# A raw Bass kernel for the recurrent layer: per-step weighted sum of x, sigmoid, and product with W2, over five hand-synchronised engines

A Trainium2 kernel in raw Bass, reviewed for correctness before it was run.

## The reference

~~~python
import numpy as np
import jax
import jax.numpy as jnp
def _softmax(x, axis=-1):
    return jax.nn.softmax(x, axis=axis)
def _gelu(x):
    return jax.nn.gelu(x, approximate=True)
def _silu(x):
    return jax.nn.silu(x)
def _sigmoid(x):
    return jax.nn.sigmoid(x)
def _layernorm(x, axis=-1, eps=1e-05):
    m = jnp.mean(x, axis=axis, keepdims=True)
    v = jnp.var(x, axis=axis, keepdims=True)
    return (x - m) / jnp.sqrt(v + eps)
def _scatter_add(tgt, idx, src, axis=0):
    return tgt.at[idx].add(src)
def _segment_sum(src, seg, n):
    return jax.ops.segment_sum(src, seg, n)
kernel_name = 'mk_rec_standalone_d1_rec_r8_17ae1a'
def setup_inputs(seed: int=0):
    np.random.seed(seed)
    _w = jnp.asarray
    def _rec_inputs():
        import jax
        import jax.numpy as jnp
        _rk = jax.random.key(seed)
        r_x = -0.000104943 + 0.999951 * jax.random.normal(jax.random.fold_in(_rk, 1), (1024, 24, 1024), jnp.float32)
        return r_x
    r_x = _rec_inputs()
    def _L0_rec_setup():
        import jax, jax.numpy as jnp
        import numpy as np
        B = 1024
        T = 24
        S = 1024
        key = jax.random.key(seed)
        k1, k2, k3, k4, k5 = jax.random.split(key, 5)
        x = jax.random.normal(k1, (B, T, S), dtype=jnp.float32)
        W1 = jax.random.normal(k2, (S, T), dtype=jnp.float32) * (1.0 / np.sqrt(T))
        b1 = jax.random.normal(k3, (S,), dtype=jnp.float32) * 0.01
        W2 = jax.random.normal(k4, (S, S), dtype=jnp.float32) * (1.0 / np.sqrt(S))
        b2 = jax.random.normal(k5, (S,), dtype=jnp.float32) * 0.01
        return {'x': x, 'W1': W1, 'b1': b1, 'W2': W2, 'b2': b2}
    _L0_rec_all = _L0_rec_setup()
    _L0_rec_in = {k: v for k, v in _L0_rec_all.items() if k in ('W1', 'b1', 'W2', 'b2')}
    del _L0_rec_all
    return {'r_x': r_x, 'L0_rec_W1': _L0_rec_in['W1'], 'L0_rec_b1': _L0_rec_in['b1'], 'L0_rec_W2': _L0_rec_in['W2'], 'L0_rec_b2': _L0_rec_in['b2']}
def reference(r_x, L0_rec_W1, L0_rec_b1, L0_rec_W2, L0_rec_b2):
    import jax
    import jax.numpy as jnp
    def _L0_rec_ref(x, W1, b1, W2, b2):
        import jax, jax.numpy as jnp
        import numpy as np
        B = 1024
        T = 24
        S = 1024
        h = jax.nn.sigmoid(jnp.einsum('bts,st->bs', x, W1) + b1)
        return h @ W2.T + b2
    y = _L0_rec_ref(r_x, L0_rec_W1, L0_rec_b1, L0_rec_W2, L0_rec_b2)
    return y
_drawn_inputs = setup_inputs
def setup_inputs(seed=0):
    import zlib
    import numpy as np
    out = dict(_drawn_inputs(seed))
    spreads = {}
    factors = {'L0_rec_b1': 8.0, 'L0_rec_b2': 3.149}
    for name, (base, spread) in spreads.items():
        noise = np.random.default_rng([zlib.crc32(name.encode()), seed]).standard_normal(out[name].shape)
        drawn = base * np.exp(spread * noise) if base else spread * noise
        out[name] = jnp.asarray(drawn.astype(out[name].dtype))
    for name, factor in factors.items():
        out[name] = (out[name] * factor).astype(out[name].dtype)
    return out
~~~

## The kernel

A first version; none has passed the check yet.

The kernel computes `sigmoid(einsum(x, W1) + b1) @ W2.T + b2` in fp32 over eight blocks, each of 512 batch rows and 256 columns of S. The tensor engine transposes x units into six PSUM banks, and the vector engine folds each unit into `acc` with a per-partition W1 scalar. The scalar engine applies the sigmoid and evacuates the products, while the GPSIMD engine accumulates them into `y`, which starts as b2. The last block is reordered by column chunk, so that the first half of its product overlaps the second half's sum and only eight short matmuls remain at the end.

~~~python
from contextlib import ExitStack
import concourse.bass as bass
from concourse import mybir
F32 = mybir.dt.float32
ALU = mybir.AluOpType
ACT = mybir.ActivationFunctionType
P = 128
BANK = 512
def rec_kernel(nc, x, W1, b1, W2, b2, out):
    B, T, S = x.shape
    O = W2.shape[0]
    JT = BANK // P
    GROUPS = B // BANK
    CW = 2
    SC = S // P
    QB = SC // CW
    BLOCKS = GROUPS * QB
    SLOTS = 6
    TS = T // SLOTS
    UPS = TS * CW
    UNITS = SLOTS * UPS
    XBANKS = 6
    OH = O // BANK
    OUTS = JT * OH
    OT = O // P
    STAGES = 4
    YS = GROUPS * JT - 1
    LAST = BLOCKS - 1
    assert B % BANK == 0 and T % SLOTS == 0 and S % (CW * P) == 0 and UNITS % XBANKS == 0 and OH == 2
    x_v = x.rearrange("(j p) t s -> j p t s", p=P)
    out_v = out.rearrange("(g j p) o -> g p j o", p=P, j=JT)
    w2_v = W2.rearrange("(h j p) s -> h p j s", p=P, j=JT)
    with ExitStack() as ctx:
        def sb(name, shape):
            return ctx.enter_context(nc.sbuf_tensor(name, shape, F32))
        def sem(name):
            return ctx.enter_context(nc.semaphore(name))
        ring = sb("ring", [P, SLOTS, JT, TS * CW * P])
        w2t = sb("w2t", [P, SC, O])
        y = sb("y", [P, GROUPS * JT, O])
        acc = sb("acc", [P, CW, BANK])
        h = sb("h", [P, CW, BANK])
        stage = sb("stage", [P, STAGES, BANK])
        w1 = sb("w1", [P, SC * T])
        b1row = sb("b1row", [SC, P])
        b1col = sb("b1col", [P, SC])
        ident = sb("ident", [P, P])
        bank = [ctx.enter_context(nc.psum_tensor(f"bank{n}", [P, BANK], F32)) for n in range(8)]
        x_loaded = [sem(f"x_loaded{r}") for r in range(SLOTS)]
        w2_loaded = [sem(f"w2_loaded{n}") for n in range(OH)]
        w1_loaded = sem("w1_loaded")
        b1_loaded = sem("b1_loaded")
        b2_loaded = sem("b2_loaded")
        ident_zeroed = sem("ident_zeroed")
        ident_ready = sem("ident_ready")
        b1_turned = sem("b1_turned")
        b1_ready = sem("b1_ready")
        w2_turned = sem("w2_turned")
        w2_copied = sem("w2_copied")
        unit_turned = sem("unit_turned")
        unit_added = sem("unit_added")
        h_ready = sem("h_ready")
        out_summed = sem("out_summed")
        out_staged = sem("out_staged")
        y_written = sem("y_written")
        y_final = sem("y_final")
        group_stored = sem("group_stored")
        stored = sem("stored")
        block = ctx.enter_context(nc.Block())
        def unit_of(blk_last, r, k):
            if not blk_last:
                t, c = divmod(k, CW)
                return r * TS + t, c, (t * CW + c) * P
            c, r3 = divmod(r, SLOTS // CW)
            return r3 * UPS + k, c, k * P
        @block.sync
        def _(sp):
            def load(i, r, last=False):
                for j in range(JT):
                    tile = (i // QB) * JT + j
                    if last:
                        c, r3 = divmod(r, SLOTS // CW)
                        src = x_v[tile, :, r3 * UPS:(r3 + 1) * UPS,
                                  ((i % QB) * CW + c) * P:((i % QB) * CW + c + 1) * P]
                        dst = ring[:, r, j, :].rearrange("p (t s) -> p t s", s=P)
                    else:
                        src = x_v[tile, :, r * TS:(r + 1) * TS, bass.ds((i % QB) * (CW * P), CW * P)]
                        dst = ring[:, r, j, :].rearrange("p (t s) -> p t s", s=CW * P)
                    sp.dma_start(dst, src).then_inc(x_loaded[r], 16)
            for n in range(OH):
                sp.dma_start(ring[:, SLOTS - OH + n, :, 0:S], w2_v[n]).then_inc(w2_loaded[n], 16)
            for r in range(SLOTS):
                if r >= SLOTS - OH:
                    sp.wait_ge(w2_turned, SC * (r - SLOTS + OH + 1))
                load(0, r)
            with sp.Fori(1, LAST) as i:
                for r in range(SLOTS):
                    sp.wait_ge(unit_turned, ((i - 1) * SLOTS + r + 1) * UPS)
                    load(i, r)
            for r in range(SLOTS):
                sp.wait_ge(unit_turned, ((LAST - 1) * SLOTS + r + 1) * UPS)
                load(LAST, r, last=True)
            for n in range(OUTS):
                sp.wait_ge(y_final, n + 1)
                j, oh = divmod(n, OH)
                sp.dma_start(out_v[GROUPS - 1][:, j, oh * BANK:(oh + 1) * BANK],
                             y[:, (GROUPS - 1) * JT + j, oh * BANK:(oh + 1) * BANK]).then_inc(stored, 16)
            sp.wait_ge(stored, 16 * OUTS)
            sp.wait_ge(group_stored, 16 * (GROUPS - 1))
        @block.tensor
        def _(pe):
            def turn_slot(i, r, last=False, between=()):
                pe.wait_ge(x_loaded[r], (i + 1) * (16 * JT))
                for k in range(UPS):
                    u = r * UPS + k
                    _, _, col = unit_of(last, r, k)
                    if not isinstance(i, int) or i > 0 or u >= XBANKS:
                        pe.wait_ge(unit_added, i * UNITS + u + 1 - XBANKS)
                    elif u < XBANKS:
                        pe.wait_ge(w2_copied, OH * SC - 8 + u + 1)
                    for j in range(JT):
                        mm = pe.transpose(bank[u % XBANKS][:, j * P:(j + 1) * P],
                                          ring[:, r, j, col:col + P], ident[:, :])
                    mm.then_inc(unit_turned, 1)
                    for n, c0, c1 in between.get(u, ()) if between else ():
                        product(i, n, c0, c1, last)
            def product(i, n, c0, c1, last):
                j, oh = divmod(n % OUTS, OH)
                src = LAST if n >= OUTS else i - 1
                seq = (i - 1) * OUTS + n
                if n % OUTS == 0:
                    pe.wait_ge(h_ready, src * CW + c1)
                if n >= 2:
                    pe.wait_ge(out_staged, seq - 1)
                for c in range(c0, c1):
                    mm = pe.matmul(bank[XBANKS + n % 2][:, :], h[:, c, j * P:(j + 1) * P],
                                   w2t[:, (src % QB) * CW + c, oh * BANK:(oh + 1) * BANK],
                                   start=(c == c0), stop=(c == c1 - 1))
                mm.then_inc(out_summed, 1)
            pe.wait_ge(ident_ready, 1)
            pe.wait_ge(b1_loaded, 16)
            pe.transpose(bank[7][:, 0:SC], b1row[:, :], ident[0:SC, 0:SC]).then_inc(b1_turned, 1)
            for n in range(OH):
                pe.wait_ge(w2_loaded[n], 16)
                for c in range(SC):
                    m = n * SC + c
                    if m == 7:
                        pe.wait_ge(b1_ready, 1)
                    if m >= 8:
                        pe.wait_ge(w2_copied, m - 7)
                    for j in range(JT):
                        mm = pe.transpose(bank[m % 8][:, j * P:(j + 1) * P],
                                          ring[:, SLOTS - OH + n, j, c * P:(c + 1) * P], ident[:, :])
                    mm.then_inc(w2_turned, 1)
            pe.wait_ge(w2_copied, OH * SC)
            for r in range(SLOTS):
                turn_slot(0, r)
            spread = {XBANKS + 5 * n: [(n, 0, CW)] for n in range(OUTS)}
            with pe.Fori(1, LAST) as i:
                for r in range(SLOTS):
                    turn_slot(i, r, between=spread)
            spread = {XBANKS + 3 * n: [(n, 0, CW)] for n in range(OUTS)}
            for n in range(OUTS):
                spread[UNITS // CW + XBANKS + 1 + 2 * n] = [(OUTS + n, 0, 1)]
            for r in range(SLOTS):
                turn_slot(LAST, r, last=True, between=spread)
            pe.wait_ge(h_ready, CW * BLOCKS)
            for n in range(OUTS):
                j, oh = divmod(n, OH)
                if n < XBANKS:
                    pe.wait_ge(unit_added, BLOCKS * UNITS - XBANKS + n + 1)
                else:
                    pe.wait_ge(out_staged, BLOCKS * OUTS - OUTS + n + 1)
                pe.matmul(bank[n][:, :], h[:, CW - 1, j * P:(j + 1) * P],
                          w2t[:, SC - 1, oh * BANK:(oh + 1) * BANK],
                          start=True, stop=True).then_inc(out_summed, 1)
        @block.vector
        def _(dve):
            def add_slot(i, r, last=False):
                for k in range(UPS):
                    u = r * UPS + k
                    t, c, _ = unit_of(last, r, k)
                    wcol = w1[:, bass.ds(((i % QB) * CW + c) * T + t, 1)]
                    dve.wait_ge(unit_turned, i * UNITS + u + 1)
                    if t == 0:
                        if not isinstance(i, int) or i > 0:
                            dve.wait_ge(h_ready, (i - 1) * CW + c + 1)
                        nc.vector.tensor_scalar(acc[:, c, :], bank[u % XBANKS][:, :], wcol, None,
                                                ALU.mult).then_inc(unit_added, 1)
                    else:
                        dve.wait_ge(unit_added, i * UNITS + u - (0 if last else 1))
                        nc.vector.scalar_tensor_tensor(out=acc[:, c, :], in0=bank[u % XBANKS][:, :], scalar=wcol,
                                                       in1=acc[:, c, :], op0=ALU.mult,
                                                       op1=ALU.add).then_inc(unit_added, 1)
            dve.wait_ge(w1_loaded, 16)
            for r in range(SLOTS):
                add_slot(0, r)
            with dve.Fori(1, LAST) as i:
                for r in range(SLOTS):
                    add_slot(i, r)
            for r in range(SLOTS):
                add_slot(LAST, r, last=True)
            for n in range(OUTS):
                j, oh = divmod(n, OH)
                dve.wait_ge(out_summed, (LAST + 1) * OUTS + n + 1)
                dve.wait_ge(y_written, YS + LAST * OUTS + n + 1)
                piece = y[:, (GROUPS - 1) * JT + j, oh * BANK:(oh + 1) * BANK]
                nc.vector.tensor_tensor(piece, bank[n][:, :], piece, ALU.add).then_inc(y_final, 1)
        @block.scalar
        def _(act):
            act.dma_start(w1[:, :].rearrange("p (c t) -> p c t", t=T), W1.rearrange("(c p) t -> p c t", p=P)).then_inc(w1_loaded, 16)
            act.dma_start(b1row[:, :], b1.rearrange("(c p) -> c p", p=P)).then_inc(b1_loaded, 16)
            act.dma_start(y[:, 0, :], b2.rearrange("(a o) -> a o", a=1).to_broadcast([P, O])).then_inc(b2_loaded, 16)
            act.wait_ge(b1_turned, 1)
            nc.scalar.copy(b1col[:, :], bank[7][:, 0:SC]).then_inc(b1_ready, 1)
            for m in range(OH * SC):
                n, c = divmod(m, SC)
                act.wait_ge(w2_turned, m + 1)
                nc.scalar.copy(w2t[:, c, n * BANK:(n + 1) * BANK], bank[m % 8][:, :]).then_inc(w2_copied, 1)
            act.wait_ge(b1_ready, 1)
            def sigmoid(i, c, done):
                act.wait_ge(unit_added, done)
                nc.scalar.activation(h[:, c, :], acc[:, c, :], ACT.Sigmoid,
                                     bias=b1col[:, bass.ds((i % QB) * CW + c, 1)]).then_inc(h_ready, 1)
            def copy_piece(seq, n):
                act.wait_ge(out_summed, seq + 1)
                act.wait_ge(y_written, YS + seq - STAGES + 1)
                nc.scalar.copy(stage[:, n % STAGES, :], bank[XBANKS + n % 2][:, :]).then_inc(out_staged, 1)
            for c in range(CW):
                sigmoid(0, c, UNITS - CW + c + 1)
            with act.Fori(1, LAST) as i:
                for n in range(OUTS):
                    copy_piece((i - 1) * OUTS + n, n)
                for c in range(CW):
                    sigmoid(i, c, i * UNITS + UNITS - CW + c + 1)
            for n in range(OUTS):
                copy_piece((LAST - 1) * OUTS + n, n)
            sigmoid(LAST, 0, LAST * UNITS + UNITS // CW)
            for n in range(OUTS):
                copy_piece(LAST * OUTS + n, n)
            sigmoid(LAST, 1, BLOCKS * UNITS)
        @block.gpsimd
        def _(pool):
            nc.gpsimd.memset(ident[:, :], 0.0).then_inc(ident_zeroed, 1)
            pool.wait_ge(ident_zeroed, 1)
            nc.gpsimd.affine_select(out=ident[:, :], in_=ident[:, :], compare_op=ALU.not_equal, fill=1.0, base=0,
                                    pattern=[[-1, P]], channel_multiplier=1).then_inc(ident_ready, 1)
            pool.wait_ge(b2_loaded, 16)
            for k in range(1, GROUPS * JT):
                nc.gpsimd.tensor_copy(y[:, k, :], y[:, 0, :]).then_inc(y_written, 1)
            pool.wait_ge(y_written, YS)
            def add_piece(g, seq, n):
                j, oh = divmod(n, OH)
                piece = y[:, g * JT + j, oh * BANK:(oh + 1) * BANK]
                pool.wait_ge(out_staged, seq + 1)
                pool.wait_ge(y_written, YS + seq - OUTS + 1)
                nc.gpsimd.tensor_tensor(piece, stage[:, n % STAGES, :], piece, ALU.add).then_inc(y_written, 1)
            for g in range(GROUPS - 1):
                with pool.Fori(g * QB, (g + 1) * QB) as m:
                    for n in range(OUTS):
                        add_piece(g, m * OUTS + n, n)
                pool.wait_ge(y_written, YS + (g + 1) * QB * OUTS)
                pool.dma_start(out_v[g], y[:, g * JT:(g + 1) * JT, :]).then_inc(group_stored, 16)
            with pool.Fori((GROUPS - 1) * QB, LAST) as m:
                for n in range(OUTS):
                    add_piece(GROUPS - 1, m * OUTS + n, n)
            for n in range(OUTS):
                add_piece(GROUPS - 1, LAST * OUTS + n, n)
_INS = ["r_x", "L0_rec_W1", "L0_rec_b1", "L0_rec_W2", "L0_rec_b2"]
def kernel(**inputs):
    import numpy as np
    import concourse.bacc as bacc
    from concourse.bass_utils import run_bass_kernel_spmd as run
    nc = bacc.Bacc("TRN2", target_bir_lowering=False, num_devices=1)
    arrays, args = {}, []
    for name in _INS:
        a = np.ascontiguousarray(inputs[name])
        arrays[f"in_{name}"] = a
        args.append(nc.dram_tensor(f"in_{name}", a.shape, mybir.dt.from_np(a.dtype), kind="ExternalInput").ap())
    b, s = inputs["r_x"].shape[0], inputs["L0_rec_W2"].shape[0]
    args.append(nc.dram_tensor("out_y", (b, s), F32, kind="ExternalOutput").ap())
    rec_kernel(nc, *args)
    r = run(nc, [arrays], core_ids=[0])
    return r.results[0]["out_y"]
~~~

## The check

The check is the build for the chip, then a run in the instruction-level simulator with its race detector on. The run must end, and the outputs must be finite and agree with the reference within bounds. The ways it can end:

A. it passes
B. a data race: two accesses to the same memory (SBUF, PSUM or DRAM) that nothing orders, a PSUM bank conflict among them
C. a semaphore race: a wait that different increments can meet, or an increment or clear that is not ordered with a wait and can change what the wait sees
D. deadlock or hang: instructions wait on each other for ever, whether the build finds the cycle, the simulator stops, or the run times out
E. NaN or inf turns up in an output or on the way
F. wrong values: finite, but they differ from the reference by more than the check allows
G. a read of memory that was never written or still holds another tile's data, or an access out of bounds
H. the build refuses the kernel: no space, an operand or instruction that the hardware rules do not allow, or a check of the builder such as low-precision accumulation
I. the chip stops the program with an error

## The review, before the run

The constants are QB=4, BLOCKS=8, LAST=7, UPS=8, UNITS=48, OUTS=8 and YS=7. SBUF takes about 178 KiB per partition, of which ring is 96 and w2t and y are 32 each. PSUM is exactly eight banks.

**ring.** SP refills slot r after `((i - 1) * SLOTS + r + 1) * UPS` turns, which is exactly the end of that slot in block i-1. PE waits for `(i + 1) * (16 * JT)`, so all four DMAs must land, and no later load of that slot can start before PE has passed this wait. W2 borrows slots 4 and 5, and x enters them after `w2_turned` 8 and 16. Safe.

**Banks 0–5.** Bank `u % XBANKS` was last used by global unit G-6, and the wait is for G-5 additions. 48 is a multiple of 6, so this holds across blocks. At the start PE waits for all 16 `w2_copied`. Bank 7's early b1 use is closed by `b1_ready` before m=7.

**Banks 6–7.** For n>=2, `out_staged >= seq - 1` proves that the copy of seq-2 is done. For n=0 and 1 there is no such wait. The cover is `h_ready >= 2*i`: `sigmoid(i-1, 1)` stands after the copies of pieces 6 and 7 in the ScalarE program. The Trainium skill's PSUM page calls the ScalarE queue strict FIFO, so completion of the sigmoid implies those copies. This cross-engine handover on ScalarE rests on program order instead of its own counter.

**acc.** In ordinary blocks the previous writer is u-2, and the wait is for `i*48 + u - 1`. In the last block it is u-1, and the wait is for `i*48 + u`. The t=0 overwrite waits for the sigmoid that read the same chunk. Sigmoid thresholds are 47 and 48 in ordinary blocks, and 24 and 48 in the last; each matches that chunk's final unit.

**h.** Before any sigmoid overwrites h, ScalarE has passed `out_summed` for all eight products of the preceding block. `sigmoid(LAST, 1)` runs after `out_summed` 64, when no product reads the old chunk 1.

**stage and y.** Stage slot reuse needs `y_written` = seq+4, which is 7+(seq-4)+1. The first four waits ask for 4 to 7, which the seven b2 copies supply. A piece's earlier add is seq-8, counted at seq, and that is the wait. Group 0 is stored after 39. The final VectorE adds wait for 64+n, the count of the last GPSIMD add on that piece.

**Tail.** The last block's products sit at u=6..27 (step 3) and u=31..45 (step 2), with no key collision. Their seqs are 48–55 and 56–63. Final matmuls wait for `unit_added` 379+n on banks 0–5, and for `out_staged` 63 and 64 on banks 6–7. VectorE waits for `out_summed` 65+n. `stored` reaches 128 and `group_stored` 16.

**Deadlock.** Product 0 of block i comes after unit 6. It needs sigmoids of block i-1, which need only block i-1 units and products already issued. In the last block, product 8 at u=31 needs chunk 0 complete at unit 23 and product 7 from u=27. No cycle.

**Layouts.** Normal columns `(t * CW + c) * P` match the `[t, 256]` load; the last block's `k * P` matches `[8, 128]`. The W1 column, b1 column and w2t chunk indices agree with `i % QB`. The final matmuls use chunk 7. Each x or W2 transpose fills a quarter of a bank, the b1 copy reads only the `0:SC` columns that its transpose wrote, and each group starts cleanly, so no unwritten memory is read. VectorE never takes two PSUM inputs, and GPSIMD never touches PSUM.

**Numerics.** Everything is fp32, with short sums and a bounded sigmoid.

The least trusted places are the n=0 and 1 handover of banks 6 and 7, and the builder's handling of loop-register operands. The latter include `i // QB`, `wcol` and the bias as pointer scalars at register offsets, and register-valued waits. No arithmetic fault was found in either.

Chances: A 0.69, B 0.09, C 0.03, D 0.03, E 0.01, F 0.04, G 0.02, H 0.08, I 0.01.

Forecast: A

## The result

The version passed the check.

## Why

The version passed: it was built, the run ended, the race detector reported nothing, and the values agreed with the reference. No earlier try and no run with a line left out is shown. The orderings below are therefore read from the code, and every "would have" is not run.

**Banks 6 and 7, products 0 and 1.** `if n >= 2:` leaves these two without a wait on `out_staged`. In the loop, products 0 and 1 follow the previous block's pieces 6 and 7 into these banks. Product 7 of that block only waited for pieces up to 5 to be copied.

The cover is `pe.wait_ge(h_ready, src * CW + c1)`. For trip i it asks for 2i, which `sigmoid(i-1, 1)` supplies. In the ScalarE program that sigmoid stands after the `copy_piece` calls for pieces 6 and 7. The Trainium skill's PSUM page calls that queue strict FIFO. Had the sigmoids stood just before the copies of pieces 6 and 7, `h_ready` would have proved nothing about those two copies, and a product could have overwritten a sum not yet copied.

**The last block.** Its products of block 6 follow units 6, 9, …, 27. The first products of its own chunk 0 follow units 31, 33, …, 45. On PE, product 7 stands before product 8.

Product 8 waits for `h_ready` 15, from `sigmoid(LAST, 0)`. That sigmoid stands after the copy of piece 55, which needs product 7. With product 8 placed first, PE would have waited on ScalarE and ScalarE on the later product 7, for ever.

**acc.** The wait `i * UNITS + u - (0 if last else 1)` follows the unit order. Ordinary blocks alternate chunks, so the previous writer of a chunk is u-2. In the last block it is u-1. Keeping the `- 1` there would have dropped the wait for the immediately preceding add on the same engine. The VectorE page says program order does not make such a read safe.

**ring.** SP refills slot r at `((i - 1) * SLOTS + r + 1) * UPS` turns, the exact end of that slot in the previous block. PE waits for `(i + 1) * (16 * JT)`, the sum of all four DMAs. No later load of that slot can start before PE has passed this wait, so DMAs of two blocks cannot mix in the count. A wait for fewer than four DMAs could have been met with one still in flight.

**Banks 0–5.** `unit_added >= i * UNITS + u + 1 - XBANKS` is the add of the bank's last user. It holds across blocks because 48 is a multiple of 6, which the assertion on `UNITS % XBANKS` keeps true.

**stage and y.** `YS + seq - STAGES + 1` is the add that frees the staging slot. `YS + seq - OUTS + 1` is, after a group's first block, the previous add on the same piece. The seven b2 copies make YS the right offset. VectorE's final adds wait for 64 + n, the last GPSIMD add on that piece.

**Not settled.** The pass does not show whether the detector accepted banks 6 and 7 through ScalarE's program order or for some other reason. It also gives no error margin.

## On a chip

The handover of banks 6 and 7 for products 0 and 1 rests on ScalarE finishing its copies before a later sigmoid; the PSUM page's strict-FIFO statement supports this, but no chip run is shown. That page also says a real overlap on a bank and quadrant raises an error and can return wrong data. The chip's sigmoid accuracy and the kernel's speed are not shown by this run.

## The review in hindsight

The forecast was right. The deciding step was to ask what covers the two products excluded by `if n >= 2:`. The review followed `h_ready` back to `sigmoid(i-1, 1)` and noted that it "stands after the copies of pieces 6 and 7 in the ScalarE program". That turned a missing wait into an indirect one.

The counts for the last block mattered as much: the review placed product 7 at unit 27 before product 8 at unit 31, which rules out the cycle through ScalarE. It did not spell out that the sigmoid also stands behind the copy of piece 55, though naming product 7 implies it.

One phrase is loose. "Short sums" fits the 24-step sum, but the product runs over 1024 columns, split into chunks of 128 that are accumulated in PSUM, in `y` and in the tail add. The pass shows the error was within bounds, not that the sums were short.

The review also named the builder's handling of loop-register operands as little trusted; the build accepted them.

## What to carry to other kernels

Where a reuse has no wait of its own, look for a wait that covers it indirectly, and check both the program order on the engine that raises that count and whether that engine finishes its instructions in that order. When a last trip is peeled and reordered, recompute every "previous writer" distance and place each waiter and its supplier on their engines in code order. When several DMAs share a semaphore, wait for the whole sum and make sure the next batch cannot start earlier, because partial counts do not say which data has landed.
